# A change to a kernel

A Trainium2 kernel in raw Bass. Each change is traced through the code before it is run; then its result is given, and at the end why.

## The inputs

From the reference program:

~~~python
kernel_name = 'mk_lm_tower_d1_tok_ids512_r4_e4caa2'
~~~

The reference program's inputs, by name, type and shape:

~~~text
x: int32 [8, 256]
L0_tok_pos_table: float32 [512, 128]
L0_tok_nest_table: float32 [16, 128]
L0_tok_seg_table: float32 [8, 128]
L0_tok_W: float32 [384, 128]
L0_attn_W1: float32 [512, 128]
L0_attn_b1: float32 [512]
L0_attn_ln_g: float32 [128]
L0_attn_ln_b: float32 [128]
L0_attn_W2: float32 [128, 128]
L0_attn_b2: float32 [128]
L0_ffn_expert_weights: float32 [1024, 2]
L0_ffn_expert_indices: int32 [1024, 2]
L0_ffn_w1: float32 [8, 128, 512]
L0_ffn_w2: float32 [8, 512, 128]
~~~

## The kernel

This version passes the check below. Parts that the changes do not touch are left out, as marked.

~~~python
import concourse.bass as bass
from concourse import mybir
from contextlib import ExitStack
F32, BF16, I32 = mybir.dt.float32, mybir.dt.bfloat16, mybir.dt.int32
ALU = mybir.AluOpType
ACT = mybir.ActivationFunctionType
P = 128
B, S, D = 8, 256, 128
CH = S // P
NC = B * CH
H, HD = 8, 16
NEST, SEG = 16, 8
PIECES = ((0, 0), (0, 1), (1, 0), (0, 2), (1, 1), (2, 0))
MOVES = tuple(tuple((slot, tuple(side for side in range(2) if pair[side] == piece))
                    for slot, pair in enumerate(PIECES) if piece in pair) for piece in range(3))
NMOVES = sum(len(moves) for moves in MOVES)
KS = HD * len(PIECES)
SC = S + P
HALVES = ((0, 2, 4, 6), (1, 3, 5, 7))
E, FF = 8, 512
FC = FF // P
TM = 1024
MC = TM // P
TOPK = 2
NA = TM * TOPK
NB = (NA + E * (P - 1)) // P
ROW = D + 2
NOBODY = 1 << 20
EPS = 1e-5
PR = 8
RING = 4
LOOPED = NB // RING * RING
AHEAD = 4
R = AHEAD
GR = AHEAD + 2
def build(nc, x, pos_table, nest_table, seg_table, tok_W, W1, b1, ln_g, ln_b, W2, b2, route_w, route_e, w1, w2, out):
    ctx = ExitStack()
    with ctx:
        def sb(name, shape, dt=F32):
            return ctx.enter_context(nc.sbuf_tensor(name, shape, dt))
        def pb(name):
            return ctx.enter_context(nc.psum_tensor(name, [P, 512], F32))
        def sem(name):
            return ctx.enter_context(nc.semaphore(name))
        ident = sb("ident", [P, P])
# ... lines 46 to 60 left out
        PW = sb("PW", [P, CH, D])
# ... lines 62 to 78 left out
        h_all = sb("h_all", [P, NC, D])
        STAT_X, STAT_O, STAT_H = range(3)
        bst = sb("bst", [P, 2, 3, CH, 6])
        mv = sb("mv", [P, 2, 3, CH, 2])
        ve = sb("ve", [P, 2, 3, CH])
        rstd = sb("rstd", [P, 2, 3, CH])
        mhalf = sb("mhalf", [P, 3, CH])
# ... lines 86 to 124 left out
        xb = sb("xb", [P, NB, ROW])
        xbT = sb("xbT", [P, NB * P])
        def scan_row(n, dt=F32):
            v = xbT[0:B, S * n:S * (n + 1)]
            return v if dt == F32 else v.bitcast(dt)
# ... lines 130 to 138 left out
        slots_dram = nc.dram_tensor("slots_dram", (NB * P, ROW), F32, kind="Internal").ap()
        y_dram = nc.dram_tensor("y_dram", (NA, D), F32, kind="Internal").ap()
        bank = [pb(f"bank{i}") for i in range(8)]
        SCORE, PROJ, OUTC, OTB, XB = (0, 1, 2, 3), bank[4], bank[5], bank[6], bank[7]
        names = """ids_in small_in cols_in attnw_in bias_in pos_in rts_in w2_in ident0 ident_ready sel0 sel_ready upper0 upper_ready
        consts rows idx_ready o_cnt c_cnt del dep low nst sgi sgf code_ready tab0 rows_reordered tr_ps tabs_ready w1t_ps w1t_ready pw_ps pw_ready raw0 raw_ready
        pc1 pc2 pc3 pieces_ready code_ps onehot_ready embed_ps h_ready bst_s mv_s ve_s rstd_s xn_ready xt_ps xt_ready
        qk_ps qk_ready gv_ps g_ready v_ready p1_s r1_s p2_s p3_s scores_ps probs_ready masked av_done ot_ready o_ps
        xo_ready xot_ps xa_ready z_ready y_ps h2_ready stored vz
        e_f chosen_s restart_s ranked counted prefix_ps prefix_ready rnd blocks_s slots_ready owner_ready
        xb0 slots_cleared rows_meta xm_ready scattered xbt_ps xbt_ready
        hid_ps hid_ready ye_ps yw_ready ysum_ready out_ready"""
        s = {n: sem(n) for n in names.split()}
        w1_in = [sem(f"w1_in{i}") for i in range(RING)]
        y_out = [sem(f"y_out{i}") for i in range(RING)]
        XB_PARTS = [(n, min(4, NB - n)) for n in range(0, NB, 4)]
        xb_in = [sem(f"xb_in{i}") for i in range(len(XB_PARTS))]
        yb_in = [sem(f"yb_in{i}") for i in range(MC // 2)]
        stk = [sem(f"stacks_in{i}") for i in range(R)]
        def parts(step):
            return [n for n, b, count in ((STAT_X, step + AHEAD, B), (STAT_O, step - 1, B), (STAT_H, step - 3, TM // S)) if 0 <= b < count]
        block = ctx.enter_context(nc.Block())
        @block.sync
        def _(sp):
            sp.dma_start(ids[:, :], x).then_inc(s["ids_in"], 16)
            sp.dma_start(nest_sb[:, :], nest_table).then_inc(s["small_in"], 16)
            sp.dma_start(seg_sb[:, :], seg_table).then_inc(s["small_in"], 16)
# ... lines 166 to 178 left out
            def stack(b):
                q = b % 2
                if b >= R:
                    sp.wait_ge(s["scores_ps"], 4 * (b - R + 1))
                for piece in range(3):
                    sp.wait_ge(s[("p1_s", "p2_s", "p3_s")[piece]], b + 1)
                    for slot, sides in MOVES[piece]:
                        row = stacks[HD * slot:HD * (slot + 1), b % R, :, :, :]
                        if len(sides) == 2:
                            sp.dma_start(row, qkp[piece][:, q, :, :]).then_inc(stk[b % R], 16)
                        else:
                            sp.dma_start(row[:, :, sides[0], :], qkp[piece][:, q, sides[0], :]).then_inc(stk[b % R], 16)
            def store(b):
                sp.wait_ge(s["h2_ready"], b + 1)
                sp.dma_start(out[b].rearrange("(c p) d -> p c d", p=P), h_all[:, CH * b:CH * b + CH, :]).then_inc(s["stored"], 16)
            sp.wait_ge(s["xb0"], 2)
            sp.dma_start(slots_dram.rearrange("(i p) n -> p i n", p=P), xb[:, :, :]).then_inc(s["slots_cleared"], 16)
            for b in range(B):
                stack(b)
# ... lines 198 to 202 left out
            def stage(i, q, first):
                if not first:
                    sp.wait_ge(s["hid_ps"], i - RING + 1)
                e = sp.value_load(owner[0:1, bass.ds(i, 1)], min_val=0, max_val=E - 1)
                sp.dma_start(w1s[q][:, :], w1[bass.ds(e, 1)].rearrange("a p f -> (a p) f")).then_inc(w1_in[q], 16)
# ... lines 208 to 210 left out
            for b in range(TM // S, B - 1):
                store(b)
            sp.wait_ge(s["scattered"], 16 * MC * TOPK)
            for j, (n, m) in enumerate(XB_PARTS):
                sp.dma_start(xb[:, n:n + m, :], slots_dram[P * n:P * (n + m), :].rearrange("(i p) n -> p i n", p=P)).then_inc(xb_in[j], 16)
            store(B - 1)
            with sp.Fori(RING, LOOPED, RING) as i:
# ... lines 218 to 221 left out
            for q in range(RING):
                sp.wait_ge(y_out[q], 16 * len(range(q, NB, RING)))
            for j in range(MC // 2):
                n = 2 * j
                sp.dma_start(yb[:, n:n + 2, :, :], y_dram[TOPK * P * n:TOPK * P * (n + 2), :].rearrange("(c p k) d -> p c k d", p=P, k=TOPK)).then_inc(yb_in[j], 16)
            for n in range(0, MC, 2):
                sp.wait_ge(s["out_ready"], n // 2 + 1)
# ... lines 229 to 231 left out
        def _(pool):
            g = nc.gpsimd
            g.memset(ident[:, :], 0.0).then_inc(s["ident0"], 1)
            g.memset(sel[:, :, :, :], 0.0).then_inc(s["sel0"], 1)
            g.memset(upper[:, :], 1.0).then_inc(s["upper0"], 1)
            pool.wait_ge(s["ident0"], 1)
            g.affine_select(out=ident[:, :], in_=ident[:, :], compare_op=ALU.not_equal, fill=1.0, base=0,
                            pattern=[[-1, P]], channel_multiplier=1).then_inc(s["ident_ready"], 1)
            g.iota(rowi[:, :], pattern=[[0, 1]], base=0, channel_multiplier=1).then_inc(s["rows"], 1)
            pool.wait_ge(s["sel0"], 1)
            v = sel[:, :, :, :].rearrange("k t b (q r) -> k t b q r", r=32)
            for t in range(2):
                for r in range(3):
                    g.memset(v[:, t, :, r, 16 * t:16 * t + (NEST, SEG)[t]], 1.0).then_inc(s["sel0"], 1)
            pool.wait_ge(s["sel0"], 7)
            for t in range(2):
                g.affine_select(out=sel[:, t, :, :], in_=sel[:, t, :, :], compare_op=ALU.is_equal, fill=0.0, base=0,
                                pattern=[[1, B], [0, P]], channel_multiplier=-1).then_inc(s["sel_ready"], 1)
            g.memset(vpad[:, :, :, :, :], 0.0).then_inc(s["vz"], 1)
            pool.wait_ge(s["upper0"], 1)
            g.affine_select(out=upper[:, :], in_=upper[:, :], compare_op=ALU.is_gt, fill=0.0, base=0,
                            pattern=[[1, P]], channel_multiplier=-1).then_inc(s["upper_ready"], 1)
            g.memset(xb[:, :, :], 0.0).then_inc(s["xb0"], 1)
            pool.wait_ge(s["xb0"], 1)
            g.memset(xb[:, :, D:D + 1].bitcast(I32), NOBODY).then_inc(s["xb0"], 1)
            g.iota(block_no[:, :, :], pattern=[[1, NB], [0, E]], base=0, channel_multiplier=0, allow_small_or_imprecise_dtypes=True).then_inc(s["rows"], 1)
            g.iota(xrow[:, :, :, D:D + 1].bitcast(I32), pattern=[[TOPK * P, MC], [1, TOPK], [0, 1]], base=0, channel_multiplier=TOPK).then_inc(s["rows_meta"], 1)
            pool.wait_ge(s["rts_in"], 32)
            g.tensor_copy(xrow[:, :, :, D + 1:D + 2], rw[:, :, :]).then_inc(s["rows_meta"], 1)
            def root(step):
                pool.wait_ge(s["ve_s"], step + AHEAD + 1)
                q, n = step % 2, parts(step)
                lo, hi = n[0], n[-1] + 1
                g.tensor_tensor(rstd[:, q, lo:hi, :], ve[:, q, lo:hi, :], mhalf[:, lo:hi, :], ALU.pow).then_inc(s["rstd_s"], 1)
            def mask(b, n):
                G = 4 * b + n
                pool.wait_ge(s["probs_ready"], G + 1)
                a = probs[:, G % PR, :, 0:2 * P]
                g.affine_select(out=a, in_=a, compare_op=ALU.is_ge, fill=0.0, base=0,
                                pattern=[[0, 2], [0, 2], [1, P]], channel_multiplier=-1).then_inc(s["masked"], 1)
            def gated(b):
                pool.wait_ge(s["xa_ready"], b + 1)
                if b:
                    pool.wait_ge(s["y_ps"], b)
                g.tensor_tensor(z[:, :], xa[:, :], gate[:, b % GR, :], ALU.mult).then_inc(s["z_ready"], 1)
            def scatter(n):
                c, k = n // TOPK, n % TOPK
                pool.wait_ge(s["xm_ready"], c + 1)
                if n == 0:
                    pool.wait_ge(s["slots_ready"], 1)
                    pool.wait_ge(s["slots_cleared"], 16)
                    pool.wait_ge(s["rows_meta"], 2)
                g.indirect_dma_start(slots_dram, bass.IndirectOffsetOnAxis(ap=slot[:, n:n + 1].bitcast(mybir.dt.uint32), axis=0),
                                     xrow[:, c, k, :], None).then_inc(s["scattered"], 16)
            pool.wait_ge(s["consts"], 1)
            for step in range(-AHEAD, 0):
                root(step)
            mask(0, 0)
            sent = 0
            for b in range(B + 2):
                if b < B:
                    mask(b, 1)
                    mask(b, 2)
                if b >= 2:
                    gated(b - 2)
                if b < B:
                    mask(b, 3)
                if parts(b):
                    root(b)
                if b + 1 < B:
                    mask(b + 1, 0)
                while sent < min(2 * TOPK * max(b - 3, 0), MC * TOPK, 3 * max(b - 3, 0)):
                    scatter(sent)
                    sent += 1
            while sent < MC * TOPK:
                scatter(sent)
                sent += 1
            assert sent == MC * TOPK
            def scatter_y(i, q):
                pool.wait_ge(s["yw_ready"], i + 1)
                number = xb[:, i, D:D + 1]
                g.indirect_dma_start(y_dram, bass.IndirectOffsetOnAxis(ap=number.bitcast(mybir.dt.uint32), axis=0),
                                     yw[q][:, :], None, bounds_check=NA - 1, oob_is_err=False).then_inc(y_out[q], 16)
            for i in range(NB):
                scatter_y(i, i % RING)
        @block.scalar
        def _(act):
# ... lines 319 to 335 left out
            a.activation(W1T[:, 1:3, :].rearrange("p k (r h) -> p k r h", h=H),
                         PROJ[:, P:3 * P].rearrange("p (k h r) -> p k r h", k=2, h=H), ACT.Copy).then_inc(s["w1t_ready"], 1)
            a.activation(W2T[:, :], OUTC[:, 0:D], ACT.Copy).then_inc(s["w1t_ready"], 1)
            act.wait_ge(s["tabs_ready"], 1)
            act.wait_ge(s["vz"], 1)
            def evac_x(b):
                act.wait_ge(s["xt_ps"], b + 1)
                if b >= 2:
                    act.wait_ge(s["gv_ps"], b - 1)
                a.activation(xT[:, b % 2, :], XB[:, S:2 * S], ACT.Copy).then_inc(s["xt_ready"], 1)
            def project(b):
                q = b % 2
                act.wait_ge(s["qk_ps"], b + 1)
                if b >= 2:
                    act.wait_ge(s["p3_s"], b - 1)
                for side in range(2):
                    a.activation(qk[:, q, side, :], PROJ[:, side * S:side * S + S], ACT.Silu,
                                 bias=(q_col, k_col)[side]).then_inc(s["qk_ready"], 1)
            def gate_v(b):
                q = b % R
                act.wait_ge(s["gv_ps"], b + 1)
                if b >= R:
                    act.wait_ge(s["av_done"], 2 * (b - R + 1))
                if b >= GR:
                    act.wait_ge(s["z_ready"], b - GR + 1)
                a.activation(gate[:, b % GR, :], PROJ[:, 0:S], ACT.Silu, bias=gate_col).then_inc(s["g_ready"], 1)
                src = PROJ[:, S:2 * S].rearrange("p (c j e r) -> p c j e r", c=CH, e=2, r=HD)
                for e in range(2):
                    a.activation(vpad[:, q, :, e::2, HD * e:HD * e + HD], src[:, :, :, e, :], ACT.Silu).then_inc(s["v_ready"], 1)
            def silu(b, n):
                G = 4 * b + n
                act.wait_ge(s["scores_ps"], G + 1)
                if G >= PR:
                    act.wait_ge(s["av_done"], (G - PR) // 2 + 1)
                i = 2 * (G % 2)
                for k in range(2):
                    last = a.activation(probs[:, G % PR, k, :], bank[SCORE[i + k]][:, 0:SC], ACT.Silu, scale=HD ** -0.5)
                last.then_inc(s["probs_ready"], 1)
            def evac_o(b):
                act.wait_ge(s["av_done"], 2 * b + 2)
                if b:
                    act.wait_ge(s["o_ps"], b)
                a.activation(oT[:, :], OTB[:, 0:S], ACT.Copy).then_inc(s["ot_ready"], 1)
            def affine(b):
                act.wait_ge(s["xot_ps"], b + 1)
                if b:
                    act.wait_ge(s["z_ready"], b)
                a.activation(xa[:, :], OUTC[:, S:2 * S], ACT.Identity, scale=g_col, bias=b_col).then_inc(s["xa_ready"], 1)
            for b in range(AHEAD - 1):
                evac_x(b)
                project(b)
                if b == AHEAD - 2:
                    silu(0, 0)
                gate_v(b)
            for b in range(B + 2):
                if b < B:
                    silu(b, 1)
                if b + 3 < B:
                    evac_x(b + 3)
                if 1 <= b <= B:
                    evac_o(b - 1)
# ... lines 397 to 406 left out
                if b + 3 < B:
                    gate_v(b + 3)
            def gelu(i, q, first):
                act.wait_ge(s["hid_ps"], i + 1)
                if not first:
                    act.wait_ge(s["ye_ps"], i - RING + 1)
                a.activation(hid[q][:, :], bank[q][:, :], ACT.Gelu).then_inc(s["hid_ready"], 1)
            for i in range(RING):
                gelu(i, i, True)
            with act.Fori(RING, LOOPED, RING) as i:
                for q in range(RING):
                    gelu(i + q, q, False)
            for i in range(LOOPED, NB):
                gelu(i, i % RING, False)
        @block.vector
        def _(dve):
            v = nc.vector
            v.memset(mhalf[:, :, :], -0.5).then_inc(s["consts"], 1)
            v.memset(tabT[:, :, :], 0.0).then_inc(s["tab0"], 1)
            v.memset(raw[:, 1:3, :], 0.0).then_inc(s["raw0"], 1)
# ... lines 427 to 430 left out
            opens, closes = (40, 91, 123), (41, 93, 125)
            v.tensor_scalar(cmpf[:, 6, :], ids[:, :], 39990.0, None, ALU.is_gt).then_inc(s["sgf"], 1)
            for n in range(3):
                for sign, codes, done in ((0, opens, "o_cnt"), (3, closes, "c_cnt")):
                    if n == 0:
                        v.tensor_scalar(cmpf[:, sign, :], ids[:, :], float(codes[0]), None, ALU.is_equal).then_inc(s[done], 1)
                    else:
                        dve.wait_ge(s[done], n)
                        v.scalar_tensor_tensor(cmpf[:, sign + n, :], ids[:, :], float(codes[n]), cmpf[:, sign + n - 1, :],
                                               ALU.is_equal, ALU.add).then_inc(s[done], 1)
                if n == 0:
                    dve.wait_ge(s["consts"], 2)
                    dve.wait_ge(s["sgf"], 1)
                    v.tensor_tensor_scan(segf[:, :], cmpf[:, 6, :], zeroB[:, :], 0.0, ALU.add, ALU.add).then_inc(s["sgi"], 1)
            dve.wait_ge(s["o_cnt"], 3)
            dve.wait_ge(s["c_cnt"], 3)
# ... lines 447 to 449 left out
            dve.wait_ge(s["del"], 1)
            v.tensor_tensor_scan(depth[:, :], delta[:, :], zeroB[:, :], 0.0, ALU.add, ALU.add).then_inc(s["dep"], 1)
            dve.wait_ge(s["sgi"], 2)
            v.tensor_scalar(segi8[:, :], segi[:, :], 7, None, ALU.bitwise_and).then_inc(s["sgi"], 1)
            dve.wait_ge(s["dep"], 1)
            v.tensor_tensor_scan(lowest[:, :], depth[:, :], zeroB[:, :], 0.0, ALU.min, ALU.min).then_inc(s["low"], 1)
            dve.wait_ge(s["low"], 1)
            v.tensor_tensor(nestf[:, :], depth[:, :], lowest[:, :], ALU.subtract).then_inc(s["nst"], 1)
            dve.wait_ge(s["nst"], 1)
            v.tensor_scalar(code[:, 0, :], nestf[:, :], 0.0, float(NEST - 1), ALU.max, ALU.min).then_inc(s["code_ready"], 1)
            dve.wait_ge(s["sgi"], 3)
            v.tensor_copy(code[:, 1, :], segi8[:, :]).then_inc(s["code_ready"], 1)
            dve.wait_ge(s["rows"], 1)
            v.tensor_scalar(row32[:, :], rowi[:, :], 31, None, ALU.bitwise_and).then_inc(s["idx_ready"], 1)
            dve.wait_ge(s["idx_ready"], 1)
            v.tensor_copy(rowf[:, :], row32[:, :]).then_inc(s["idx_ready"], 1)
            dve.wait_ge(s["idx_ready"], 2)
            v.tensor_scalar(rowge[:, :], rowf[:, :], 16.0, -16.0, ALU.is_ge, ALU.mult).then_inc(s["idx_ready"], 1)
            dve.wait_ge(s["idx_ready"], 3)
            v.tensor_tensor(rowcode[:, :], rowf[:, :], rowge[:, :], ALU.add).then_inc(s["idx_ready"], 1)
            dve.wait_ge(s["raw_ready"], 1)
            dve.wait_ge(s["bias_in"], 96)
            v.tensor_copy(rhs_pieces[:, :, :], raw[:, :, :]).then_inc(s["pc1"], 1)
            dve.wait_ge(s["pc1"], 1)
            v.tensor_tensor(rest[:, :, :], raw[:, :, :], rhs_pieces[:, :, :], ALU.subtract).then_inc(s["pc2"], 1)
            dve.wait_ge(s["pc2"], 1)
            v.tensor_copy(rhs_pieces[32:64, :, :], rest[32:64, :, :])
            v.tensor_copy(piece2[64:96, :, :], rest[64:96, :, :]).then_inc(s["pc3"], 1)
            dve.wait_ge(s["pc3"], 1)
            v.tensor_tensor(rhs_pieces[64:96, :, :], rest[64:96, :, :], piece2[64:96, :, :], ALU.subtract)
            v.memset(rhs_pieces[96:128, :, :], 0.0).then_inc(s["pieces_ready"], 1)
            dve.wait_ge(s["idx_ready"], 4)
            def spread(n):
                dve.wait_ge(s["code_ps"], n + 1)
                v.tensor_scalar(onehot[:, 2 * n:2 * n + 2, :], bank[SCORE[n]][:, :].rearrange("p (b s) -> p b s", b=2),
                                rowcode[:, 0:1], None, ALU.is_equal).then_inc(s["onehot_ready"], 1)
            spread(0)
            dve.wait_ge(s["pw_ready"], 1)
            def embed(b):
                q = b % 2
                hb = h_all[:, CH * b:CH * b + CH, :]
                dve.wait_ge(s["embed_ps"], b + 1)
                v.tensor_tensor(hb, XB[:, 0:S].rearrange("p (c n) -> p c n", c=CH), PW[:, :, :], ALU.add).then_inc(s["h_ready"], 1)
            made = 0
            def statistics(step):
                nonlocal made
                q, n = step % 2, parts(step)
                if STAT_X in n:
                    dve.wait_ge(s["h_ready"], step + AHEAD + 1)
                if STAT_H in n:
                    dve.wait_ge(s["h2_ready"], step - 2)
                for part in reversed(n):
                    if part == STAT_O:
                        dve.wait_ge(s["o_ps"], step)
                    for c in range(CH):
                        src = OUTC[:, P * c:P * c + P] if part == STAT_O else h_all[:, CH * (step + AHEAD if part == STAT_X else step - 3) + c, :]
                        v.bn_stats(bst[:, q, part, c, :], src).then_inc(s["bst_s"], 1)
                for part in reversed(n):
                    for c in range(CH):
                        made += 1
                        dve.wait_ge(s["bst_s"], made)
                        v.bn_aggr(mv[:, q, part, c, :], bst[:, q, part, c, :]).then_inc(s["mv_s"], 1)
                dve.wait_ge(s["mv_s"], made)
                v.tensor_scalar(ve[:, q, n[0]:n[-1] + 1, :], mv[:, q, n[0]:n[-1] + 1, :, 1], EPS, None, ALU.add).then_inc(s["ve_s"], 1)
            def normalise(b):
                q, p = b % 2, (b - AHEAD) % 2
                dve.wait_ge(s["rstd_s"], b + 1)
                if b >= 2:
                    dve.wait_ge(s["xt_ps"], b - 1)
                for c in range(CH):
                    v.tensor_scalar(xn[:, q, c, :], h_all[:, CH * b + c, :], mv[:, p, STAT_X, c, 0:1], rstd[:, p, STAT_X, c:c + 1],
                                    ALU.subtract, ALU.mult).then_inc(s["xn_ready"], 1)
            def split_first(b):
                q = b % 2
                dve.wait_ge(s["qk_ready"], 2 * (b + 1))
                if b >= 2:
                    dve.wait_ge(stk[(b - 2) % R], 16 * NMOVES * ((b - 2) // R + 1))
                v.tensor_copy(qkp[0][:, q, :, :], qk[:, q, :, :]).then_inc(s["p1_s"], 1)
            def split_rest(b):
                q = b % 2
                dve.wait_ge(s["p1_s"], b + 1)
                v.tensor_tensor(qkr[:, q, :, :], qk[:, q, :, :], qkp[0][:, q, :, :], ALU.subtract).then_inc(s["r1_s"], 1)
                if b >= AHEAD:
                    normalise2(b - AHEAD, 0)
                dve.wait_ge(s["r1_s"], b + 1)
                v.tensor_copy(qkp[1][:, q, :, :], qkr[:, q, :, :]).then_inc(s["p2_s"], 1)
                if b >= AHEAD:
                    normalise2(b - AHEAD, 1)
                dve.wait_ge(s["p2_s"], b + 1)
                v.tensor_tensor(qkp[2][:, q, :, :], qkr[:, q, :, :], qkp[1][:, q, :, :], ALU.subtract).then_inc(s["p3_s"], 1)
            def normalise2(b, c):
                p = (b + 1) % 2
                dve.wait_ge(s["rstd_s"], b + 2 + AHEAD)
                if b:
                    dve.wait_ge(s["xot_ps"], b)
                v.tensor_scalar(xo[:, c, :], OUTC[:, P * c:P * c + P], mv[:, p, STAT_O, c, 0:1], rstd[:, p, STAT_O, c:c + 1],
                                ALU.subtract, ALU.mult).then_inc(s["xo_ready"], 1)
            def residual(b):
                hb = h_all[:, CH * b:CH * b + CH, :]
                dve.wait_ge(s["y_ps"], b + 1)
                v.tensor_tensor(hb, XB[:, S:2 * S].rearrange("p (c n) -> p c n", c=CH), hb, ALU.add).then_inc(s["h2_ready"], 1)
            def normalise3(b):
                p = (b + 3) % 2
                dve.wait_ge(s["rstd_s"], b + 4 + AHEAD)
                for c in range(CH):
                    n = CH * b + c
                    v.tensor_scalar(xrow[:, n, :, 0:D], h_all[:, n, :].unsqueeze(1).to_broadcast([P, TOPK, D]),
                                    mv[:, p, STAT_H, c, 0:1], rstd[:, p, STAT_H, c:c + 1], ALU.subtract, ALU.mult).then_inc(s["xm_ready"], 1)
            def route():
                NJ = MC * TOPK
                dve.wait_ge(s["rts_in"], 32)
                v.tensor_copy(re_f[:, :], re_i[:, :, :].rearrange("p c k -> p (c k)")).then_inc(s["e_f"], 1)
                v.memset(restart[:, :, :], 1.0).then_inc(s["restart_s"], 1)
                dve.wait_ge(s["e_f"], 1)
                for e in range(E):
                    last = v.tensor_scalar(chosen[:, e, :], re_f[:, :], float(e), None, ALU.is_equal)
                last.then_inc(s["chosen_s"], 1)
                dve.wait_ge(s["restart_s"], 1)
                v.memset(restart[:, :, 0:1], 0.0).then_inc(s["restart_s"], 1)
                dve.wait_ge(s["restart_s"], 2)
                dve.wait_ge(s["chosen_s"], 1)
                v.tensor_tensor_scan(rank[:, :, :].rearrange("p e j -> p (e j)"), restart[:, :, :].rearrange("p e j -> p (e j)"),
                                     chosen[:, :, :].rearrange("p e j -> p (e j)"), 0.0, ALU.mult, ALU.add).then_inc(s["ranked"], 1)
                dve.wait_ge(s["ranked"], 1)
                v.tensor_copy(count_bf[:, :], rank[:, :, NJ - 1]).then_inc(s["counted"], 1)
                dve.wait_ge(s["prefix_ps"], 1)
                v.tensor_copy(prefix[:, :, :], OTB[:, 0:2 * E].rearrange("p (a e) -> p a e", a=2)).then_inc(s["prefix_ready"], 1)
                dve.wait_ge(s["prefix_ready"], 1)
                steps = 0
                def then(ins):
                    nonlocal steps
                    steps += 1
                    ins.then_inc(s["rnd"], 1)
                    dve.wait_ge(s["rnd"], steps)
                then(v.tensor_scalar(full_i[:, :], prefix[:, 1, :], float(P - 1), None, ALU.add))
                then(v.tensor_scalar(blocks_i[:, :], full_i[:, :], P.bit_length() - 1, None, ALU.arith_shift_right))
                then(v.tensor_copy(blocks[:, :], blocks_i[:, :]))
                then(v.tensor_tensor_scan(ends[:, :], blocks[:, :], zeros8[:, :], 0.0, ALU.add, ALU.add))
                then(v.tensor_tensor(starts[:, :], ends[:, :], blocks[:, :], ALU.subtract))
                then(v.scalar_tensor_tensor(offset[:, :], starts[:, :], float(P), prefix[:, 0, :], ALU.mult, ALU.add))
                then(v.tensor_tensor(place[:, :, :], rank[:, :, :], offset[:, :].unsqueeze(2).to_broadcast([P, E, NJ]), ALU.add))
                then(v.tensor_tensor(placed[:, :, :], place[:, :, :], chosen[:, :, :], ALU.mult))
                then(v.tensor_reduce(slot_f[:, :], placed[:, :, :].rearrange("p e j -> p j e"), mybir.AxisListType.X, ALU.add))
                v.tensor_scalar(slot[:, :], slot_f[:, :], -1.0, None, ALU.add).then_inc(s["slots_ready"], 1)
                dve.wait_ge(s["rows"], 2)
                then(v.tensor_tensor(passed[:, :, :], block_no[:, :, :], ends[:, :].unsqueeze(1).to_broadcast([P, NB, E]), ALU.is_ge))
                then(v.tensor_reduce(owner_f[:, :], passed[:, :, :], mybir.AxisListType.X, ALU.add))
                v.tensor_scalar(owner[:, :], owner_f[:, :], float(E - 1), None, ALU.min).then_inc(s["owner_ready"], 1)
            embed(0)
            statistics(-AHEAD)
            for n in range(1, B // 2):
                spread(n)
            normalise(0)
            for b in range(AHEAD - 1):
                embed(b + 1)
                statistics(b + 1 - AHEAD)
                split_first(b)
                normalise(b + 1)
                split_rest(b)
            route()
            for b in range(B + 2):
                if b + 4 < B:
                    embed(b + 4)
                if parts(b):
                    statistics(b)
                if b + 3 < B:
                    split_first(b + 3)
                if b + 4 < B:
                    normalise(b + 4)
                if b >= 2:
                    residual(b - 2)
                if b + 3 < B:
                    split_rest(b + 3)
                elif b <= B:
                    for c in range(CH):
                        normalise2(b - 1, c)
                if 3 <= b < 3 + TM // S:
                    normalise3(b - 3)
            for j, (n, m) in enumerate(XB_PARTS):
                dve.wait_ge(s["xbt_ps"], j + 1)
                v.tensor_copy(xbT[:, P * n:P * (n + m)], bank[4 + j % 2][:, 0:P * m]).then_inc(s["xbt_ready"], 1)
            def weigh(i, q, first):
                dve.wait_ge(s["ye_ps"], i + 1)
                if not first:
                    dve.wait_ge(y_out[q], (i - q) * (16 // RING))
                v.tensor_scalar(yw[q][:, :], bank[6 + q % 2][:, 0:D], xb[:, bass.ds(i, 1), D + 1], None, ALU.mult).then_inc(s["yw_ready"], 1)
            for i in range(RING):
                weigh(i, i, True)
# ... lines 638 to 642 left out
            for n in range(0, MC, 2):
                dve.wait_ge(yb_in[n // 2], 16)
                v.tensor_tensor(ysum[:, n:n + 2, :], yb[:, n:n + 2, 0, :], yb[:, n:n + 2, 1, :], ALU.add).then_inc(s["ysum_ready"], 1)
                if n:
                    dve.wait_ge(s["ysum_ready"], n // 2)
                    v.tensor_tensor(ysum[:, n - 2:n, :], ysum[:, n - 2:n, :], h_all[:, n - 2:n, :], ALU.add).then_inc(s["out_ready"], 1)
            dve.wait_ge(s["ysum_ready"], MC // 2)
            v.tensor_tensor(ysum[:, MC - 2:MC, :], ysum[:, MC - 2:MC, :], h_all[:, MC - 2:MC, :], ALU.add).then_inc(s["out_ready"], 1)
        @block.tensor
        def _(pe):
# ... lines 653 to 669 left out
            mm(XB[:, 256:256 + D], tabT[:, 0, :], tokW_sb[:, 1, :], start=True, stop=False)
            mm(XB[:, 256:256 + D], tabT[:, 1, :], tokW_sb[:, 2, :], start=False, stop=True).then_inc(s["pw_ps"], 1)
            pe.wait_ge(s["attnw_in"], 32)
            for k in range(4):
                tr(PROJ[:, P * k:P * k + P], W1_sb[:, k, :], ident[:, :])
            tr(OUTC[:, 0:D], W2_sb[:, :], ident[:, :]).then_inc(s["w1t_ps"], 1)
            pe.wait_ge(s["code_ready"], 2)
            pe.wait_ge(s["sel_ready"], 2)
            for n in range(B // 2):
                for b in (2 * n, 2 * n + 1):
                    dst = bank[SCORE[n]][:, S * (b % 2):S * (b % 2) + S]
                    mm(dst, sel[:, 0, b, :], code[:, 0, :], start=True, stop=False)
                    last = mm(dst, sel[:, 1, b, :], code[:, 1, :], start=False, stop=True)
                last.then_inc(s["code_ps"], 1)
            def embed(b):
                pe.wait_ge(s["onehot_ready"], b // 2 + 1)
                if b == 0:
                    pe.wait_ge(s["pieces_ready"], 1)
                if b >= 1:
                    pe.wait_ge(s["xt_ready"], b)
                    pe.wait_ge(s["h_ready"], b)
                for c in range(CH):
                    last = mm(XB[:, P * c:P * c + P], onehot[:, b, P * c:P * c + P], rhs_pieces[:, 0, :], start=True, stop=True)
                last.then_inc(s["embed_ps"], 1)
            def transpose_x(b):
                pe.wait_ge(s["xn_ready"], CH * (b + 1))
                if b >= AHEAD + 2:
                    pe.wait_ge(s["h2_ready"], b - AHEAD - 1)
                pe.wait_ge(s["h_ready"], b + 1)
                for c in range(CH):
                    last = tr(XB[:, S + P * c:S + P * c + P], xn[:, b % 2, c, :], ident[:, :])
                last.then_inc(s["xt_ps"], 1)
            def project_qk(b):
                pe.wait_ge(s["xt_ready"], b + 1)
                if b == 0:
                    pe.wait_ge(s["w1t_ready"], 4)
                if b:
                    pe.wait_ge(s["v_ready"], 2 * b)
                for side in range(2):
                    last = mm(PROJ[:, side * S:side * S + S], W1T[:, 1 + side, :], xT[:, b % 2, :], start=True, stop=True)
                last.then_inc(s["qk_ps"], 1)
            def project_gv(b):
                pe.wait_ge(s["qk_ready"], 2 * (b + 1))
                mm(PROJ[:, 0:S], W1T[:, 0, :], xT[:, b % 2, :], start=True, stop=True)
                for c in range(CH):
                    dst = PROJ[:, S + P * c:S + P * c + P]
                    mm(dst, xT[:, b % 2, P * c:P * c + P], W1T[:, 3, :], start=True, stop=False)
                    last = mm(dst, ones_bf[:, :], rhs_pieces[:, 1, :], start=False, stop=True)
                last.then_inc(s["gv_ps"], 1)
            def scores(b, n):
                G, q = 4 * b + n, b % R
                if n == 0:
                    pe.wait_ge(stk[q], 16 * NMOVES * (b // R + 1))
                if G >= 2:
                    pe.wait_ge(s["probs_ready"], G - 1)
                i = 2 * (G % 2)
                for k, h in enumerate(HALVES[n // 2][2 * (n % 2):2 * (n % 2) + 2]):
                    dst, kk, qq = bank[SCORE[i + k]], stacks[:, q, h, 1, :], stacks[:, q, h, 0, :]
                    mm(dst[:, P:SC], kk[:, 0:P], qq, start=True, stop=True)
                    last = mm(dst[:, 0:P], kk[:, P:S], qq[:, P:S], start=True, stop=True)
                last.then_inc(s["scores_ps"], 1)
            def attend(b, half):
                q = b % R
                pe.wait_ge(s["masked"], 4 * b + 2 * half + 2)
                if half == 0:
                    pe.wait_ge(s["v_ready"], 2 * (b + 1))
                    if b == 0:
                        pe.wait_ge(s["prefix_ready"], 1)
                    else:
                        pe.wait_ge(s["ot_ready"], b)
                for c in range(CH):
                    for j, h in enumerate(HALVES[half]):
                        pr = probs[:, (4 * b + 2 * half + j // 2) % PR, j % 2, :]
                        dst = OTB[32 * j:32 * j + 32, P * c:S]
                        last = mm(dst, vpad[:, q, c, h, :], pr[:, P:SC] if c == 0 else pr[:, 0:P],
                                  start=(half == 0 and c == 0), stop=(half == 1 and c == 1), skip_group_check=True)
                last.then_inc(s["av_done"], 1)
            def transpose_o(b):
                pe.wait_ge(s["ot_ready"], b + 1)
                if b:
                    pe.wait_ge(s["xa_ready"], b)
                for c in range(CH):
                    last = tr(OUTC[:, P * c:P * c + P], oT[:, P * c:P * c + P], ident[:, :])
                last.then_inc(s["o_ps"], 1)
            def transpose_xo(b):
                pe.wait_ge(s["xo_ready"], CH * (b + 1))
                for c in range(CH):
                    last = tr(OUTC[:, S + P * c:S + P * c + P], xo[:, c, :], ident[:, :])
                last.then_inc(s["xot_ps"], 1)
            def out_proj(b):
                pe.wait_ge(s["z_ready"], b + 1)
                pe.wait_ge(s["h_ready"], min(b + 3 + AHEAD, B))
                if b:
                    pe.wait_ge(s["h2_ready"], b)
                for c in range(CH):
                    dst = XB[:, S + P * c:S + P * c + P]
                    mm(dst, z[:, P * c:P * c + P], W2T[:, :], start=True, stop=False)
                    last = mm(dst, ones_bf[:, :], rhs_pieces[:, 2, :], start=False, stop=True)
                last.then_inc(s["y_ps"], 1)
# ... lines 769 to 775 left out
                    scores(0, 0)
                project_gv(b)
            pe.wait_ge(s["upper_ready"], 1)
            pe.wait_ge(s["counted"], 1)
            mm(OTB[:, 0:E], upper[:, :], count_bf[:, :], start=True, stop=True)
            mm(OTB[:, E:2 * E], ones_bf[:, :], count_bf[:, :], start=True, stop=True).then_inc(s["prefix_ps"], 1)
            for b in range(B + 2):
                if b < B:
                    scores(b, 1)
                if 1 <= b <= B:
                    attend(b - 1, 1)
                if b + 3 < B:
                    transpose_x(b + 3)
                if b < B:
                    scores(b, 2)
                if b >= 2:
                    transpose_xo(b - 2)
                if b + 3 < B:
                    project_qk(b + 3)
                if b < B:
                    scores(b, 3)
                if 1 <= b <= B:
                    transpose_o(b - 1)
                if b + 4 < B:
                    embed(b + 4)
                if b + 1 < B:
                    scores(b + 1, 0)
                if b + 3 < B:
                    project_gv(b + 3)
                if b >= 2:
                    out_proj(b - 2)
                if b < B:
                    attend(b, 0)
            def transpose_slots(j):
                n, m = XB_PARTS[j]
                pe.wait_ge(xb_in[j], 16)
                if j >= 2:
                    pe.wait_ge(s["xbt_ready"], j - 1)
                else:
                    pe.wait_ge(s["h2_ready"], B)
                for i in range(m):
                    last = tr(bank[4 + j % 2][:, P * i:P * i + P], xb[:, n + i, 0:D], ident[:, :])
                last.then_inc(s["xbt_ps"], 1)
            def up(i, q, first):
                pe.wait_ge(w1_in[q], 16 * (i // RING + 1) if isinstance(i, int) else (i + RING - q) * (16 // RING))
                if not first:
                    pe.wait_ge(s["hid_ready"], i - RING + 1)
                for f in range(FC):
                    last = mm(bank[q][:, P * f:P * f + P], w1s[q][:, P * f:P * f + P], xbT[:, bass.ds(i * P, P)], start=True, stop=True)
                last.then_inc(s["hid_ps"], 1)
            def down(i, q, first):
                pe.wait_ge(s["hid_ready"], i + 1)
                if not first:
                    pe.wait_ge(s["yw_ready"], i - 1)
                e = pe.value_load(owner[0:1, bass.ds(i, 1)], min_val=0, max_val=E - 1)
                for f in range(FC):
                    last = mm(bank[6 + q % 2][:, 0:D], hid[q][:, P * f:P * f + P], w2_sb[:, bass.ds(e * (FC * D) + f * D, D)],
                              start=(f == 0), stop=(f == FC - 1))
                last.then_inc(s["ye_ps"], 1)
            for j in range(2):
                transpose_slots(j)
            pe.wait_ge(s["owner_ready"], 1)
            pe.wait_ge(s["w2_in"], 16 * (B // 2))
            for i in range(2):
                pe.wait_ge(s["xbt_ready"], 1)
                up(i, i, True)
            for i in range(2, RING):
                transpose_slots(i)
                up(i, i, True)
                down(i - 2, i - 2, i < 4)
            for j in range(RING, len(XB_PARTS)):
                transpose_slots(j)
            pe.wait_ge(s["xbt_ready"], len(XB_PARTS))
            with pe.Fori(RING, LOOPED, RING) as i:
                for q in range(RING):
                    up(i + q, q, False)
# ... lines 852 to 857 left out
_INS = ["x", "L0_tok_pos_table", "L0_tok_nest_table", "L0_tok_seg_table", "L0_tok_W", "L0_attn_W1", "L0_attn_b1",
        "L0_attn_ln_g", "L0_attn_ln_b", "L0_attn_W2", "L0_attn_b2", "L0_ffn_expert_weights", "L0_ffn_expert_indices",
        "L0_ffn_w1", "L0_ffn_w2"]
def kernel(**inputs):
# ... lines 862 to 867 left out
    for name in _INS:
        a = np.ascontiguousarray(inputs[name])
        arrays[f"in_{name}"] = a
        args.append(nc.dram_tensor(f"in_{name}", a.shape, mybir.dt.from_np(a.dtype), kind="ExternalInput").ap())
    out = nc.dram_tensor("out", (8, 256, 128), mybir.dt.float32, kind="ExternalOutput").ap()
# ... lines 873 to 876 left out
~~~

## The check

Each version is built for the chip and then run in the instruction-level simulator with its race detector on. The run must end, and the outputs must be finite and agree with the reference within bounds. A version can fail by a data race, a semaphore race, a deadlock, NaN or inf, wrong values, a read of memory that it has not written, or a refusal by the build. The simulator fills memory that was never written with NaN and refuses most reads of bytes that still belong to an earlier tile.

## Change 1, to the kernel above

~~~diff
--- before.py
+++ after.py
@@ -142,7 +142,7 @@
         SCORE, PROJ, OUTC, OTB, XB = (0, 1, 2, 3), bank[4], bank[5], bank[6], bank[7]
         names = """ids_in small_in cols_in attnw_in bias_in pos_in rts_in w2_in ident0 ident_ready sel0 sel_ready upper0 upper_ready
         consts rows idx_ready o_cnt c_cnt del dep low nst sgi sgf code_ready tab0 rows_reordered tr_ps tabs_ready w1t_ps w1t_ready pw_ps pw_ready raw0 raw_ready
-        pc1 pc2 pc3 pieces_ready code_ps onehot_ready embed_ps h_ready bst_s mv_s ve_s rstd_s xn_ready xt_ps xt_ready
+        pc1 pc2 pc3 pieces_ready code_ps onehot_ready embed_ps h_ready bstx_s mvx_s vex_s rstdx_s bst_s mv_s ve_s rstd_s xn_ready xt_ps xt_ready
         qk_ps qk_ready gv_ps g_ready v_ready p1_s r1_s p2_s p3_s scores_ps probs_ready masked av_done ot_ready o_ps
         xo_ready xot_ps xa_ready z_ready y_ps h2_ready stored vz
         e_f chosen_s restart_s ranked counted prefix_ps prefix_ready rnd blocks_s slots_ready owner_ready
@@ -152,11 +152,12 @@
         w1_in = [sem(f"w1_in{i}") for i in range(RING)]
         y_out = [sem(f"y_out{i}") for i in range(RING)]
         XB_PARTS = [(n, min(4, NB - n)) for n in range(0, NB, 4)]
+        SLOT_BANKS = (4, 2) + tuple(4 + j % 2 for j in range(2, len(XB_PARTS)))
         xb_in = [sem(f"xb_in{i}") for i in range(len(XB_PARTS))]
         yb_in = [sem(f"yb_in{i}") for i in range(MC // 2)]
         stk = [sem(f"stacks_in{i}") for i in range(R)]
-        def parts(step):
-            return [n for n, b, count in ((STAT_X, step + AHEAD, B), (STAT_O, step - 1, B), (STAT_H, step - 3, TM // S)) if 0 <= b < count]
+        def later_parts(step):
+            return [n for n, b, count in ((STAT_O, step - 1, B), (STAT_H, step - 3, TM // S)) if 0 <= b < count]
         block = ctx.enter_context(nc.Block())
         @block.sync
         def _(sp):
@@ -258,9 +259,12 @@
             g.iota(xrow[:, :, :, D:D + 1].bitcast(I32), pattern=[[TOPK * P, MC], [1, TOPK], [0, 1]], base=0, channel_multiplier=TOPK).then_inc(s["rows_meta"], 1)
             pool.wait_ge(s["rts_in"], 32)
             g.tensor_copy(xrow[:, :, :, D + 1:D + 2], rw[:, :, :]).then_inc(s["rows_meta"], 1)
+            def root_x(b):
+                pool.wait_ge(s["vex_s"], b + 1)
+                g.tensor_tensor(rstd[:, b % 2, STAT_X, :], ve[:, b % 2, STAT_X, :], mhalf[:, STAT_X, :], ALU.pow).then_inc(s["rstdx_s"], 1)
             def root(step):
-                pool.wait_ge(s["ve_s"], step + AHEAD + 1)
-                q, n = step % 2, parts(step)
+                pool.wait_ge(s["ve_s"], step)
+                q, n = step % 2, later_parts(step)
                 lo, hi = n[0], n[-1] + 1
                 g.tensor_tensor(rstd[:, q, lo:hi, :], ve[:, q, lo:hi, :], mhalf[:, lo:hi, :], ALU.pow).then_inc(s["rstd_s"], 1)
             def mask(b, n):
@@ -284,28 +288,28 @@
                 g.indirect_dma_start(slots_dram, bass.IndirectOffsetOnAxis(ap=slot[:, n:n + 1].bitcast(mybir.dt.uint32), axis=0),
                                      xrow[:, c, k, :], None).then_inc(s["scattered"], 16)
             pool.wait_ge(s["consts"], 1)
-            for step in range(-AHEAD, 0):
-                root(step)
+            for b in range(AHEAD):
+                root_x(b)
             mask(0, 0)
             sent = 0
             for b in range(B + 2):
                 if b < B:
                     mask(b, 1)
                     mask(b, 2)
+                if b + AHEAD < B:
+                    root_x(b + AHEAD)
                 if b >= 2:
                     gated(b - 2)
+                if 1 <= b <= B:
+                    root(b)
                 if b < B:
                     mask(b, 3)
-                if parts(b):
-                    root(b)
                 if b + 1 < B:
                     mask(b + 1, 0)
-                while sent < min(2 * TOPK * max(b - 3, 0), MC * TOPK, 3 * max(b - 3, 0)):
+                upto = {4: 2, 5: 4, 6: 7, 7: 10}.get(b, MC * TOPK if b >= B else 0)
+                while sent < upto:
                     scatter(sent)
                     sent += 1
-            while sent < MC * TOPK:
-                scatter(sent)
-                sent += 1
             assert sent == MC * TOPK
             def scatter_y(i, q):
                 pool.wait_ge(s["yw_ready"], i + 1)
@@ -387,7 +391,7 @@
                 if b == AHEAD - 2:
                     silu(0, 0)
                 gate_v(b)
-            for b in range(B + 2):
+            for b in range(B + 1):
                 if b < B:
                     silu(b, 1)
                 if b + 3 < B:
@@ -411,7 +415,9 @@
                 if not first:
                     act.wait_ge(s["ye_ps"], i - RING + 1)
                 a.activation(hid[q][:, :], bank[q][:, :], ACT.Gelu).then_inc(s["hid_ready"], 1)
-            for i in range(RING):
+            gelu(0, 0, True)
+            affine(B - 1)
+            for i in range(1, RING):
                 gelu(i, i, True)
             with act.Fori(RING, LOOPED, RING) as i:
                 for q in range(RING):
@@ -490,19 +496,26 @@
                 hb = h_all[:, CH * b:CH * b + CH, :]
                 dve.wait_ge(s["embed_ps"], b + 1)
                 v.tensor_tensor(hb, XB[:, 0:S].rearrange("p (c n) -> p c n", c=CH), PW[:, :, :], ALU.add).then_inc(s["h_ready"], 1)
+            def statistics_x(b):
+                dve.wait_ge(s["h_ready"], b + 1)
+                for c in range(CH):
+                    v.bn_stats(bst[:, b % 2, STAT_X, c, :], h_all[:, CH * b + c, :]).then_inc(s["bstx_s"], 1)
+                for c in range(CH):
+                    dve.wait_ge(s["bstx_s"], CH * b + c + 1)
+                    v.bn_aggr(mv[:, b % 2, STAT_X, c, :], bst[:, b % 2, STAT_X, c, :]).then_inc(s["mvx_s"], 1)
+                dve.wait_ge(s["mvx_s"], CH * (b + 1))
+                v.tensor_scalar(ve[:, b % 2, STAT_X, :], mv[:, b % 2, STAT_X, :, 1], EPS, None, ALU.add).then_inc(s["vex_s"], 1)
             made = 0
             def statistics(step):
                 nonlocal made
-                q, n = step % 2, parts(step)
-                if STAT_X in n:
-                    dve.wait_ge(s["h_ready"], step + AHEAD + 1)
+                q, n = step % 2, later_parts(step)
                 if STAT_H in n:
                     dve.wait_ge(s["h2_ready"], step - 2)
                 for part in reversed(n):
                     if part == STAT_O:
                         dve.wait_ge(s["o_ps"], step)
                     for c in range(CH):
-                        src = OUTC[:, P * c:P * c + P] if part == STAT_O else h_all[:, CH * (step + AHEAD if part == STAT_X else step - 3) + c, :]
+                        src = OUTC[:, P * c:P * c + P] if part == STAT_O else h_all[:, CH * (step - 3) + c, :]
                         v.bn_stats(bst[:, q, part, c, :], src).then_inc(s["bst_s"], 1)
                 for part in reversed(n):
                     for c in range(CH):
@@ -512,8 +525,8 @@
                 dve.wait_ge(s["mv_s"], made)
                 v.tensor_scalar(ve[:, q, n[0]:n[-1] + 1, :], mv[:, q, n[0]:n[-1] + 1, :, 1], EPS, None, ALU.add).then_inc(s["ve_s"], 1)
             def normalise(b):
-                q, p = b % 2, (b - AHEAD) % 2
-                dve.wait_ge(s["rstd_s"], b + 1)
+                q = p = b % 2
+                dve.wait_ge(s["rstdx_s"], b + 1)
                 if b >= 2:
                     dve.wait_ge(s["xt_ps"], b - 1)
                 for c in range(CH):
@@ -539,7 +552,7 @@
                 v.tensor_tensor(qkp[2][:, q, :, :], qkr[:, q, :, :], qkp[1][:, q, :, :], ALU.subtract).then_inc(s["p3_s"], 1)
             def normalise2(b, c):
                 p = (b + 1) % 2
-                dve.wait_ge(s["rstd_s"], b + 2 + AHEAD)
+                dve.wait_ge(s["rstd_s"], b + 1)
                 if b:
                     dve.wait_ge(s["xot_ps"], b)
                 v.tensor_scalar(xo[:, c, :], OUTC[:, P * c:P * c + P], mv[:, p, STAT_O, c, 0:1], rstd[:, p, STAT_O, c:c + 1],
@@ -550,7 +563,7 @@
                 v.tensor_tensor(hb, XB[:, S:2 * S].rearrange("p (c n) -> p c n", c=CH), hb, ALU.add).then_inc(s["h2_ready"], 1)
             def normalise3(b):
                 p = (b + 3) % 2
-                dve.wait_ge(s["rstd_s"], b + 4 + AHEAD)
+                dve.wait_ge(s["rstd_s"], b + 3)
                 for c in range(CH):
                     n = CH * b + c
                     v.tensor_scalar(xrow[:, n, :, 0:D], h_all[:, n, :].unsqueeze(1).to_broadcast([P, TOPK, D]),
@@ -596,26 +609,27 @@
                 then(v.tensor_reduce(owner_f[:, :], passed[:, :, :], mybir.AxisListType.X, ALU.add))
                 v.tensor_scalar(owner[:, :], owner_f[:, :], float(E - 1), None, ALU.min).then_inc(s["owner_ready"], 1)
             embed(0)
-            statistics(-AHEAD)
+            statistics_x(0)
             for n in range(1, B // 2):
                 spread(n)
             normalise(0)
             for b in range(AHEAD - 1):
                 embed(b + 1)
-                statistics(b + 1 - AHEAD)
+                statistics_x(b + 1)
                 split_first(b)
                 normalise(b + 1)
                 split_rest(b)
             route()
-            for b in range(B + 2):
+            for b in range(B + 1):
                 if b + 4 < B:
                     embed(b + 4)
-                if parts(b):
+                    statistics_x(b + 4)
+                if b >= 1:
                     statistics(b)
+                if b + 4 < B:
+                    normalise(b + 4)
                 if b + 3 < B:
                     split_first(b + 3)
-                if b + 4 < B:
-                    normalise(b + 4)
                 if b >= 2:
                     residual(b - 2)
                 if b + 3 < B:
@@ -627,7 +641,9 @@
                     normalise3(b - 3)
             for j, (n, m) in enumerate(XB_PARTS):
                 dve.wait_ge(s["xbt_ps"], j + 1)
-                v.tensor_copy(xbT[:, P * n:P * (n + m)], bank[4 + j % 2][:, 0:P * m]).then_inc(s["xbt_ready"], 1)
+                v.tensor_copy(xbT[:, P * n:P * (n + m)], bank[SLOT_BANKS[j]][:, 0:P * m]).then_inc(s["xbt_ready"], 1)
+                if j == 1:
+                    residual(B - 1)
             def weigh(i, q, first):
                 dve.wait_ge(s["ye_ps"], i + 1)
                 if not first:
@@ -779,25 +795,25 @@
             pe.wait_ge(s["counted"], 1)
             mm(OTB[:, 0:E], upper[:, :], count_bf[:, :], start=True, stop=True)
             mm(OTB[:, E:2 * E], ones_bf[:, :], count_bf[:, :], start=True, stop=True).then_inc(s["prefix_ps"], 1)
-            for b in range(B + 2):
+            for b in range(B + 1):
                 if b < B:
                     scores(b, 1)
-                if 1 <= b <= B:
+                if b >= 1:
                     attend(b - 1, 1)
                 if b + 3 < B:
                     transpose_x(b + 3)
                 if b < B:
                     scores(b, 2)
+                if b + 4 < B:
+                    embed(b + 4)
                 if b >= 2:
                     transpose_xo(b - 2)
                 if b + 3 < B:
                     project_qk(b + 3)
                 if b < B:
                     scores(b, 3)
-                if 1 <= b <= B:
+                if b >= 1:
                     transpose_o(b - 1)
-                if b + 4 < B:
-                    embed(b + 4)
                 if b + 1 < B:
                     scores(b + 1, 0)
                 if b + 3 < B:
@@ -811,10 +827,12 @@
                 pe.wait_ge(xb_in[j], 16)
                 if j >= 2:
                     pe.wait_ge(s["xbt_ready"], j - 1)
-                else:
-                    pe.wait_ge(s["h2_ready"], B)
+                if j == 1:
+                    pe.wait_ge(s["probs_ready"], 4 * B)
+                if j == 3:
+                    pe.wait_ge(s["xa_ready"], B)
                 for i in range(m):
-                    last = tr(bank[4 + j % 2][:, P * i:P * i + P], xb[:, n + i, 0:D], ident[:, :])
+                    last = tr(bank[SLOT_BANKS[j]][:, P * i:P * i + P], xb[:, n + i, 0:D], ident[:, :])
                 last.then_inc(s["xbt_ps"], 1)
             def up(i, q, first):
                 pe.wait_ge(w1_in[q], 16 * (i // RING + 1) if isinstance(i, int) else (i + RING - q) * (16 // RING))
@@ -832,16 +850,21 @@
                     last = mm(bank[6 + q % 2][:, 0:D], hid[q][:, P * f:P * f + P], w2_sb[:, bass.ds(e * (FC * D) + f * D, D)],
                               start=(f == 0), stop=(f == FC - 1))
                 last.then_inc(s["ye_ps"], 1)
-            for j in range(2):
-                transpose_slots(j)
+            transpose_slots(0)
+            transpose_slots(1)
+            pe.wait_ge(s["xbt_ready"], 1)
+            up(0, 0, True)
+            transpose_xo(B - 1)
+            up(1, 1, True)
+            out_proj(B - 1)
             pe.wait_ge(s["owner_ready"], 1)
             pe.wait_ge(s["w2_in"], 16 * (B // 2))
-            for i in range(2):
-                pe.wait_ge(s["xbt_ready"], 1)
-                up(i, i, True)
+            pe.wait_ge(s["xbt_ready"], 2)
             for i in range(2, RING):
                 transpose_slots(i)
                 up(i, i, True)
+                if i == 3:
+                    pe.wait_ge(s["h2_ready"], B)
                 down(i - 2, i - 2, i < 4)
             for j in range(RING, len(XB_PARTS)):
                 transpose_slots(j)
~~~

### Trace

1. Hunks in order.
- Names: adds `bstx_s mvx_s vex_s rstdx_s`.
- `SLOT_BANKS = (4, 2, 4, 5, 4, 5)`; `later_parts` drops STAT_X.
- Pool: `root_x(b)`; `root` waits `ve_s >= step`; the loop is reordered; new scatter quota.
- ACT: loop to B+1; `affine(B - 1)` after `gelu(0)`.
- DVE: `statistics_x`; new counts in `normalise`, `normalise2` and `normalise3`; `normalise(b+4)` before `split_first`; `residual(B - 1)` after slot copy 1.
- PE: loop to B+1; `embed(b+4)` before `transpose_xo`; slot part 1 in bank 2; the tail interleaves `up(0)`, `transpose_xo(7)`, `up(1)`, `out_proj(7)`; the `h2_ready` wait moves before `down(1)`.

2. Do the new counts match? `statistics` runs at b=1..8, one `ve_s` each, so `root(b)` waits for exactly the b-th. STAT_O is present for steps 1..8 and STAT_H for 3..6, so lo:hi is 1:2 or 1:3. `normalise2(b)` needs `root(b+1)`, the (b+1)-th `rstd_s`, and waits b+1. Its p=(b+1)%2 agrees. `normalise3(b)` needs `root(b+3)` and waits b+3, in step b+3, after `statistics(b+3)`. The X path: prelude b=0..3, loop b+4=4..7, eight of each; `normalise(b)` waits `rstdx_s >= b+1`, with slot b%2 on both sides. Counts agree.

3. Are the reused two-deep buffers still guarded?
`ve[b%2, X]` is rewritten by `statistics_x(b)` after `normalise(b-1)` waited `rstdx_s >= b`, so `root_x(b-2)` has read it. `rstd[b%2, X]` is rewritten after `vex_s >= b+1`. Before that, DVE `embed(b)` waited `embed_ps >= b+1`, and PE `embed(b)` waited `xt_ready >= b`, which implies `xn_ready` of b-1; `normalise(b-2)` has therefore finished.
For O and H: before `statistics(b)`, `normalise2(b-2)` in step b-1 waited `rstd_s >= b-1`, so `root(b-2)` has read `ve`. For rstd O, `o_ps >= b` implies `xa_ready >= b-1`, hence the reads of `normalise2(b-2)` and earlier. For rstd H, `root(5)` against `normalise3(0)`: the latter precedes `statistics(5)` on the DVE queue, whose increment gates pool; the skill says ACT and DVE queues are strict FIFO, and `residual(2)` and a wait on its `h2_ready` (`>= 3`) lie between them. Nothing found.

4. Main loop for deadlock, middle trip b=3. Pool: mask(3,1), mask(3,2), root_x(7), gated(1), root(3), mask(3,3). `root(3)` now precedes mask(3,3). It needs `statistics(3)`: `o_ps >= 3`, from `transpose_o(2)`, which needs `ot_ready` 3, `attend(2,1)`, and masked >= 12 = mask(2,3), already in trip 2. Ahead of `transpose_o(2)` on PE stand scores(3,3), needing `probs_ready >= 14` = silu(3,1), and `project_qk(6)`, needing `xt_ready` 7 and `v_ready` 12. None needs mask(3,3). DVE's `embed(7)` needs PE's, which needs `xt_ready >= 7` from `evac_x(6)`; ACT has that after silu(3,1) and PE has `transpose_x(6)` before it. `normalise(7)` needs `root_x(7)` behind mask(3,2), which needs silu(3,2); that does not depend on `split_first(6)`. Lines of ACT between evac_o and gate_v are left out, so silu(b,2), project and affine cannot be placed exactly. No cycle on the printed lines.

5. Does the earlier PE `embed(b+4)` clash in XB (bank 7)? Earlier readers: `evac_x(b+3)`, covered by `xt_ready >= b+4`; `residual(b-3)`, covered by `transpose_x(b+3)`'s `h2_ready >= b-2`, at b=3 `>= 1`; DVE `embed(b+3)`, covered by `h_ready`. The following `out_proj(b-2)` waits `h_ready >= min(b+5, 8)`, so DVE has read the embedding. Closed by these waits.

6. First and last trips. b=0: DVE embed(4), statistics_x(4), no statistics; pool does root_x(4), no root. b=8: PE attend(7,1), transpose_xo(6), transpose_o(7), out_proj(6); DVE statistics(8), residual(6), `normalise2(7)` by the elif; pool gated(6), root(8), then the scatters. The removed b=9 trips carried xo(7), out_proj(7), affine(7), residual(7); each reappears once. Pool keeps B+2, so gated(7) runs at b=9.

7. Scatters: quota 2, 4, 7, 10, then 16 at b=8. At b=7 n reaches 9, c=4, `xm_ready >= 5`, from normalise3(2) in DVE trip 5. At b=8 c=7 needs 8, from trip 6. The assert sees 16.

8. Tail cycle? PE slots(0) needs `xb_in[0]`: SP waits store(6) (`h2_ready >= 7`, residual(6)) and scattered 256; pool issues those before gated(7). Slots(1) needs `probs_ready >= 32`, ACT's main loop. DVE copies 0 and 1 wait `xbt_ps` 1 and 2. PE up(0) waits `xbt_ready` 1; ACT gelu(0) gets `hid_ps` 1; PE transpose_xo(7) needs `xo_ready` 16, given; ACT affine(7) gets `xot_ps` 8; pool gated(7) gets `xa_ready` 8 and `y_ps >= 7`; out_proj(7) gets `z_ready` 8, `h2_ready >= 7`. DVE residual(7), after copy 1, gets `y_ps` 8. Copy 2 needs slots(2), issued after out_proj(7). The chain is linear. SP's store(7) sits after all xb loads and is released by residual(7). up(1) needs `w1_in[1]`; its initial staging is partly left out but precedes the store loop.

9. PSUM banks in the tail.
- Bank 4, slots(0): PROJ's last readers are gate_v(7); attend(7,0) waited `v_ready` 16, and ACT issues gate before v.
- Bank 2, slots(1): last read by silu G=31, `probs_ready` 32. up(2) rewrites it after `xbt_ready >= 2`.
- Banks 0 and 1, up(0) and up(1): read by G=30, covered by the same wait of 32, which precedes up(0).
- Bank 5: transpose_xo(7) follows DVE's reads by `xo_ready` 16; slots(3) waits `xa_ready >= 8`.
- Slots(2) on bank 4 waits copy 0; slots(4) waits `xbt_ready` 3, copy 2; slots(5) waits 4, copy 3.
- Bank 6, down(0): evac_o(7) finished, since transpose_o(7) waited `ot_ready` 8.
- Bank 7, down(1): `h2_ready >= 8` stands before it at i=3.

10. Data of the early `up`. up(0) and up(1) read xbT columns 0:256; copy 0 writes 0:512. up(2), up(3) likewise. Copy 1 writes 512:1024, disjoint. `owner_ready` and `w2_in` still precede down(0). `first` is true for all four gelus, so no `ye_ps` wait was lost. xbT also holds scan rows, all consumed before embedding.

11. Does hid[0] share bytes with xa, z or gate, now still used after gelu(0) writes? Those allocations are left out; the printed lines show no such view.

12. Legality: `root_x` is the same GpSimd pow on SBUF, [P, 2]; bn_stats forms are unchanged; four more semaphores are added.

13. Weighing: no fault found. The riskiest new access is down(1) and slots(3) against residual(7) and affine(7); `pe.wait_ge(s["h2_ready"], B)` and `pe.wait_ge(s["xa_ready"], B)` close them. The remaining doubt is the unseen ACT lines and allocations. The forecast is a pass.

Verdict before the run: it passes the check (chance of passing: 86 in 100).

### Result

The version passed the check.

## Why change 1 passed

A near version failed with a data race:

~~~text
PsumBankConflict: PSUM bank conflict (core 0): PE WRITE(bank7) and the earlier DVE READ(bank7) both use PSUM bank 7, partitions 0-31, and nothing orders them: the earlier instruction is DVE instruction #249 and engine PE is only synchronized with DVE instructions through #248.
Prior Instruction I-1535 : DVE TensorTensor wait:S[y_ps]>=8 out=[dt.float32@h_all_set+1792:[[2048, 128], [1, 256]]] in=[dt.float32@bank7_set+256:[[512, 128], [1, 256]], dt.float32@h_all_set+1792:[[2048, 128], [1, 256]]] op=AluOpType.add  update:S[h2_ready]++1
[cut]
~~~

From that version to this one:

~~~diff
--- before.py
+++ after.py
@@ -864,4 +864,6 @@
                 transpose_slots(i)
                 up(i, i, True)
+                if i == 3:
+                    pe.wait_ge(s["h2_ready"], B)
                 down(i - 2, i - 2, i < 4)
             for j in range(RING, len(XB_PARTS)):
~~~

The easiest break was in the new tail. `out_proj(B - 1)` writes XB, which is bank 7, and `residual(B - 1)` now reads it after slot copy 1. `down(1)` writes `bank[6 + q % 2]`, with q = 1 also bank 7.

None of `down(1)`'s other waits covers that read. `hid_ready >= 2` comes from ACT. The last DVE count awaited before it is `xbt_ready >= 2`, in `transpose_slots(3)`, and copy 1 precedes the residual. The added `if i == 3: pe.wait_ge(s["h2_ready"], B)` waits for the eighth residual.

The near version lacks only those two lines. Its message names DVE #249, the add with `y_ps>=8` that updates `h2_ready`, and says PE is synchronized only through #248, likely copy 1. The PE instruction is cut; it is likely `down(1)`'s first matmul. In the kernel before the change, the `else` wait on `h2_ready` in `transpose_slots` gave this protection.

The rule comes from the message and from the Trainium skill's PSUM page: a TensorE write and a VectorE access to one bank and quadrant must be ordered, and on trn2 an overlap raises `PSUM_COLLISION`. The near version on a chip: not run.

The other early bank reuses are held too: bank 2 by `probs_ready >= 32`, bank 5 by `xa_ready >= 8`.

The trace in hindsight. The forecast was right. Step 9 decided it: "Bank 7, down(1): `h2_ready >= 8` stands before it at i=3", and step 13 ranked that access among the riskiest, which the near run confirms. Recounted: six slot parts for NB = 23, scatters 2, 4, 7, 10, 16, and `scattered` 256 all hold.

Steps 4, 6, 8, 10 and 11 rested in part on left-out lines: the ACT order within a trip, the place of the old `affine(7)`, the initial staging for `up(1)`, the last use of the scan rows in xbT, and whether `hid[0]` shares bytes with live buffers. The pass settles these for the simulator: no deadlock and no race was reported. It settles nothing about the chip.

To carry over. When a last-stage read of a PSUM bank is moved later than the waits that used to cover it, find the next writer of that bank and check that the count it awaits includes that read, not just an earlier instruction of the same engine.
